# A change to a kernel

A Trainium2 kernel in Tile. Each change is traced through the code before it is run; then its result is given, and at the end why.

## The inputs

From the reference program:

~~~python
kernel_name = 'mk_prb_d1_jaxref_r4_0970cb'
_drawn_inputs = setup_inputs
def setup_inputs(seed: int=0):
    np.random.seed(seed)
    _w = jnp.asarray
    def _L0_attn_setup():
        import jax, jax.numpy as jnp
        import numpy as np
        B, L, D = (2, 512, 256)
        H, HD = (16, 64)
        LD = 64
        key = jax.random.key(seed)
        ks = jax.random.split(key, 6)
        s = lambda fan_in: 1.0 / np.sqrt(fan_in)
        x_bld = jax.random.normal(ks[0], (B, L, D), dtype=jnp.float32)
        Wq = jax.random.normal(ks[1], (D, H, HD), dtype=jnp.float32) * s(D)
        Wkv_down = jax.random.normal(ks[2], (D, LD), dtype=jnp.float32) * s(D)
        Wk_up = jax.random.normal(ks[3], (LD, H, HD), dtype=jnp.float32) * s(LD)
        Wv_up = jax.random.normal(ks[4], (LD, H, HD), dtype=jnp.float32) * s(LD)
        Wout = jax.random.normal(ks[5], (H, HD, D), dtype=jnp.float32) * s(H * HD)
        return {'x_bld': x_bld, 'Wq': Wq, 'Wkv_down': Wkv_down, 'Wk_up': Wk_up, 'Wv_up': Wv_up, 'Wout': Wout}
    _L0_attn_in = _L0_attn_setup()
    def _L0_ffn_setup():
        import jax, jax.numpy as jnp
        import numpy as np
        D_MODEL = 256
        key = jax.random.key(seed)
        k_x, k_w, k_a1, k_a2 = jax.random.split(key, 4)
        x = jax.random.normal(k_x, (4, 512, D_MODEL), dtype=jnp.float32)
        weight = jax.random.normal(k_w, (D_MODEL, D_MODEL), dtype=jnp.float32) * 0.02
        aux_weight1 = jax.random.normal(k_a1, (D_MODEL, D_MODEL), dtype=jnp.float32) * 0.02
        aux_weight2 = jax.random.normal(k_a2, (D_MODEL, D_MODEL), dtype=jnp.float32) * 0.02
        bias = jnp.zeros((D_MODEL,), dtype=jnp.float32)
        return {'x': x, 'weight': weight, 'aux_weight1': aux_weight1, 'aux_weight2': aux_weight2, 'bias': bias}
    _L0_ffn_in = _L0_ffn_setup()
    _d = {'L0_attn_x_bld': _L0_attn_in['x_bld'], 'L0_attn_Wq': _L0_attn_in['Wq'], 'L0_attn_Wkv_down': _L0_attn_in['Wkv_down'], 'L0_attn_Wk_up': _L0_attn_in['Wk_up'], 'L0_attn_Wv_up': _L0_attn_in['Wv_up'], 'L0_attn_Wout': _L0_attn_in['Wout'], 'L0_ffn_weight': _L0_ffn_in['weight'], 'L0_ffn_aux_weight1': _L0_ffn_in['aux_weight1'], 'L0_ffn_aux_weight2': _L0_ffn_in['aux_weight2'], 'L0_ffn_bias': _L0_ffn_in['bias']}
    _x0 = _d['L0_attn_x_bld']
    _d['L0_attn_x_bld'] = jax.random.normal(jax.random.fold_in(jax.random.key(seed), 1), (8, 1024, 256), dtype=_x0.dtype)
    del _x0
    return _d
def setup_inputs(seed=0):
    import zlib
    import numpy as np
    out = dict(_drawn_inputs(seed))
    spreads = {'L0_ffn_bias': (0.0, 0.1)}
    factors = {}
    for name, (base, spread) in spreads.items():
        noise = np.random.default_rng([zlib.crc32(name.encode()), seed]).standard_normal(out[name].shape)
        drawn = base * np.exp(spread * noise) if base else spread * noise
        out[name] = jnp.asarray(drawn.astype(out[name].dtype))
    for name, factor in factors.items():
        out[name] = (out[name] * factor).astype(out[name].dtype)
    return out
~~~

## The kernel

This version passes the check below. Parts that the changes do not touch are left out, as marked.

~~~python
import math
from contextlib import ExitStack, nullcontext
import concourse.bass as bass
import concourse.tile as tile
from concourse import mybir
from concourse.masks import make_identity
from concourse._compat import with_exitstack
F32 = mybir.dt.float32
FR = mybir.dt.float32r
F16 = mybir.dt.float16
BF = mybir.dt.bfloat16
I32 = mybir.dt.int32
AF = mybir.ActivationFunctionType
ALU = mybir.AluOpType
AX = mybir.AxisListType
PSUM = bass.MemoryType.PSUM
EPS = 1e-5
POOL_LO = 0.95
HI_DVE = 256
MAN = []
XPB = 2
AB = 2
SB = 2
PB = 4
HB = 4
TB = 4
YB = 2
QB = 2
NM = 4
YN = 4
YTB = 2
MOVE = "sync"
TU = (7.5, 14.5)
# ... lines 34 to 39 stand in the diff
VSC = 64.0
@with_exitstack
def kernel_body(
    ctx: ExitStack,
    tc: tile.TileContext,
    x: bass.AP,
    wq: bass.AP,
    wdown: bass.AP,
    wkup: bass.AP,
    wvup: bass.AP,
    wout: bass.AP,
    fw: bass.AP,
    fa1: bass.AP,
    fa2: bass.AP,
    fbias: bass.AP,
    out: bass.AP,
):
    nc = tc.nc
    B, L, D = x.shape
    H = wq.shape[1]
    NP = H // 2
    NQ, NY = min(NM, NP), min(YN, NP)
    NG = NP // NY
    NB = L // 128
    NT = L // 512
    assert D == 256 and wq.shape[2] == 64 and wdown.shape[1] == 64
    const = ctx.enter_context(tc.tile_pool(name="const", bufs=1))
    ident = const.tile([128, 128], F32, name="ident")
    make_identity(nc, ident)
    mask = const.tile([128, 1024], BF, name="mask")
    nc.gpsimd.memset(mask, 0.0)
    nc.gpsimd.affine_select(
        out=mask[:, 896:1024],
        in_=mask[:, 896:1024],
        pattern=[[-1, 128]],
        compare_op=ALU.is_ge,
        fill=-3.0e38,
        base=0,
        channel_multiplier=1,
    )
    GH = const.tile([128, 2, NP, 128], F16, name="GH")
    GL = const.tile([128, 2, NP, 128], F16, name="GL")
    VOH = const.tile([128, NP, 256], F16, name="VOH")
    VOL = const.tile([128, NP, 256], F16, name="VOL")
    WDH = const.tile([128, 2, 128], F16, name="WDH")
    WDL = const.tile([128, 2, 128], F16, name="WDL")
    W3H = const.tile([128, 2, 256], F16, name="W3H")
    W3L = const.tile([128, 2, 256], F16, name="W3L")
    BI = const.tile([2, 256], FR, name="BI")
    ON2 = const.tile([2, 128], FR, name="ON2")
    nc.gpsimd.memset(ON2.bitcast(F32), 1.0)
    IT = const.tile([128, 1], F32, name="IT")
    IS = const.tile([128, 1], F32, name="IS")
    T8 = const.tile([128, 1], F32, name="T8")
    OM = const.tile([128, 1], F32, name="OM")
    TS = const.tile([128, 1], F32, name="TS")
# ... lines 96 to 131 stand in the diff
        )
        yield
        nc.vector.tensor_scalar(
            r.bitcast(I32), r.bitcast(I32), -1, 0x5F3759DF, ALU.mult, ALU.add
        )
        nc.vector.tensor_scalar(v, v, -0.5, None, ALU.mult)
        yield
        for _ in range(3):
            nc.vector.tensor_tensor(w, r, r, ALU.mult)
            yield
            nc.vector.tensor_tensor(w, w, v, ALU.mult)
            yield
            nc.vector.scalar_tensor_tensor(r, w, 1.5, r, ALU.add, ALU.mult)
            yield
        nc.vector.tensor_scalar(r, r, XSC, None, ALU.mult)
# ... lines 147 to 161 stand in the diff
            yield
        xhl = sp.tile([128, 2, 4, 256], F16, tag="xhl", name="xhl", bufs=1)
        XN[b, T] = xp.tile([128, 2, 4, 2, 128], F16, tag="xN", name="xN")
        nc.scalar.copy(xhl[:, 0, :, :], xn)
        yield
        nc.vector.tensor_tensor(xhl[:, 1, :, :], xn, xhl[:, 0, :, :], ALU.subtract)
        nc.sync.dma_start(
            XN[b, T].rearrange("p s k a t -> p (s k a) t"),
            xhl.rearrange("p s k d -> p (s k d)"),
# ... lines 171 to 234 stand in the diff
                pt[:, a * 128 : (a + 1) * 128],
                wd[:, a, :, :].rearrange("p r c -> p (r c)"),
                ident,
# ... lines 238 to 251 stand in the diff
        nc.vector.tensor_tensor(di, di, eG[:, 2:3], ALU.subtract)
        nc.vector.tensor_scalar(di, di, 1, None, ALU.arith_shift_right)
        nc.vector.tensor_scalar(di, di, -(1 << 23), None, ALU.bitwise_and)
# ... lines 255 to 369 stand in the diff
            CKL[b] = xp.tile([64, L], F16, tag="ckl", name="ckl")
            VV[b] = xp.tile([128, NB, 130], F16, tag="vv", name="vv")
            nc.gpsimd.memset(VV[b], 1.0)
        ckh, ckl, vv = CKH[b], CKL[b], VV[b]
        xH, xL = XN[b, T][:, 0, :, :, :], XN[b, T][:, 1, :, :, :]
        cs = slice(T * 512, (T + 1) * 512)
        ps = ps_x.tile([128, 4, 128], F32, tag="px", name="psc")
        n = 0
        for w_, x_ in ((WDH, xH), (WDH, xL), (WDL, xH)):
            for a in range(2):
                nc.tensor.matmul(
                    ps, w_[:, a, :], x_[:, :, a, :], start=(n == 0), stop=(n == 5)
                )
                n += 1
        pf = ps.rearrange("p k t -> p (k t)")
        nc.scalar.activation(ckh[:, cs], pf, AF.Identity, scale=IT)
        nc.vector.scalar_tensor_tensor(
            ckl[:, cs], pf[0:64, :], IT[0:64, :], ckh[0:64, cs], ALU.mult, ALU.subtract
        )
        yield
        vt = sp.tile([128, 512], F16, tag="vt", name="vt", bufs=1)
        nc.scalar.activation(vt, pf, AF.Identity, scale=IS)
        nc.vector.scalar_tensor_tensor(
            vt[64:128, :], pf[64:128, :], IS[64:128, :], vt[64:128, :], ALU.mult, ALU.subtract
        )
        v2 = sp.tile([128, 4, 2, 64], F16, tag="v2", name="v2", bufs=1)
        nc.sync.dma_start(v2.rearrange("p j t c -> p j (t c)"), vt, transpose=True)
        yield
        yield
        nc.vector.tensor_copy(
            vv[:, T * 4 : T * 4 + 4, :].rearrange("p j (t c) -> p j t c", c=65)[:, :, :, 0:64],
            v2,
        )
    def ffn(b, T, ii):
        xH, xL = XN[b, T][:, 0, :, :, :], XN[b, T][:, 1, :, :, :]
        ps = ps_x.tile([128, 256], F32, tag="px", name="psf")
        n = 0
        for x_, w_ in ((xH, W3H), (xL, W3H), (xH, W3L)):
            for a in range(2):
                nc.tensor.matmul(
                    ps, x_[:, ii, a, :], w_[:, a, :], start=(n == 0), stop=False
                )
                n += 1
        nc.tensor.matmul(ps, ON2, BI, start=False, stop=True)
        th = sp.tile([128, 256], F32, tag="th", name="th", bufs=2)
        nc.scalar.activation(th, ps, AF.Tanh, scale=TS)
        xs = xb[b][:, T * 4 + ii, :]
        nc.gpsimd.tensor_tensor(xs, xs, th, ALU.add)
    def proj_q(b, T, p):
        xH, xL = XN[b, T][:, 0, :, :, :], XN[b, T][:, 1, :, :, :]
        g = p // NQ
        if p % NQ == 0:
            QX[b, T, g] = [
                hp.tile([128, NQ, 512], F16, tag=f"q{i}", name=f"q{i}", bufs=QB)
                for i in range(3)
            ]
        q0, q1, qt = QX[b, T, g]
        ps = ps_x.tile([128, 4, 128], F32, tag="px", name="psq")
        n = 0
        for w_, x_ in ((GH, xH), (GH, xL), (GL, xH)):
            for a in range(2):
                nc.tensor.matmul(
                    ps, w_[:, a, p, :], x_[:, :, a, :], start=(n == 0), stop=(n == 5)
                )
                n += 1
        split(q0[:, p % NQ, :], qt[:, p % NQ, :], ps.rearrange("p k t -> p (k t)"), T8)
        if p % NQ == NQ - 1:
            getattr(nc, MOVE).dma_start(q1[0:64, :, :], q0[64:128, :, :])
            getattr(nc, MOVE).dma_start(q1[64:128, :, :], qt[64:128, :, :])
            getattr(nc, MOVE).dma_start(q0[64:128, :, :], qt[0:64, :, :])
        yield
    GROUPS = (
        [(((0, 0), (1, 128), (2, 384), (3, 768)), ((3, 2), (1, 0)))],
        [
            (((4, 0), (7, 640)), ((4,), (7,))),
            (((5, 0), (6, 768)), ((5,), (6,))),
        ],
    )
    class Group:
        pass
    def scores(unit, h, gi):
        b, T, p = unit
        q = QX[b, T, p // NQ][h]
# ... lines 453 to 456 left out
        k.width = sum((i + 1) * 128 for i, _ in pieces)
        k.P = pp.tile([128, 1664], F32, tag="P", name="P", bufs=PB)
        for ti, tl in enumerate(tiles):
            ps = ps_s.tile([128, 1024], F32, tag="ps", name="pss")
            nm = sp.tile([128, 2], F32, tag="nm", name="nm", bufs=8)
            for a, i in enumerate(tl):
                n = (i + 1) * 128
                qs = slice((i % 4) * 128, (i % 4 + 1) * 128)
                v = ps[:, a * 512 : a * 512 + n]
                for c in range(0, n, 512):
                    e = min(c + 512, n)
                    nc.tensor.matmul(
                        v[:, c:e], q[:, p % NQ, qs], CKH[b][:, c:e], start=True, stop=False
                    )
                    nc.tensor.matmul(
                        v[:, c:e], q[0:64, p % NQ, qs], CKL[b][:, c:e], start=False, stop=True
                    )
            for a, i in enumerate(tl):
                n = (i + 1) * 128
                v = ps[:, a * 512 : a * 512 + n]
                nc.vector.tensor_tensor_reduce(
# ... lines 478 to 482 left out
                    op0=ALU.add,
# ... lines 484 to 488 left out
            yield ti, len(tiles)
        W = k.width
        hl = pp.tile([128, 2, 1664], F16, tag="hl", name="hl", bufs=HB)
        k.t = pp.tile([128, 26, 128], F16, tag="hlt", name="hlt", bufs=TB)
# ... lines 493 to 495 left out
        nc.scalar.copy(hi[:, :wh], k.P[:, :wh])
# ... lines 497 to 499 left out
        nc.gpsimd.tensor_tensor(lo[:, :wp_], k.P[:, :wp_], hi[:, :wp_], ALU.subtract)
        if wp_ < W:
            nc.vector.tensor_tensor(lo[:, wp_:], k.P[:, wp_:W], hi[:, wp_:], ALU.subtract)
# ... lines 503 to 505 left out
        fifo.append(k)
    accs = {}
    fifo = []
    todo = []
    def weighted(k, i, o):
        b, T, p = k.unit
        vv = VV[b]
        key = (k.unit, k.h)
        if key not in accs:
            accs[key] = [ps_a.tile([128, 4, 66], F32, tag="acc", name="acc"), 0]
        rec = accs[key]
        acc = rec[0]
        ii = i % 4
        for j in range(i + 1):
            hi = k.t[:, o // 128 + j, :]
            lo = k.t[:, k.nb + o // 128 + j, :]
            f = rec[1] == 0
            rec[1] += 1
            l = rec[1] == 16 * T + 10
            nc.tensor.matmul(acc[:, ii, 0:65], hi, vv[:, j, 0:65], start=f, stop=False)
            nc.tensor.matmul(acc[:, ii, 0:64], hi, vv[:, j, 65:129], start=False, stop=False)
            nc.tensor.matmul(acc[:, ii, 0:65], lo, vv[:, j, 0:65], start=False, stop=l)
        if l:
            g = p // NY
            if (b, T, g) not in Y:
                Y[b, T, g] = hp.tile([128, 4, 2 * NY, 64], F32, tag="y", name="y", bufs=YB)
            rl = sp.tile([128, 4], F32, tag="rl", name="rl", bufs=2)
            nc.vector.reciprocal(rl, acc[:, :, 64])
            nc.vector.tensor_tensor(
                Y[b, T, g][:, :, 2 * (p % NY) + k.h, :],
                acc[:, :, 0:64],
                rl.unsqueeze(2).to_broadcast([128, 4, 64]),
                ALU.mult,
            )
            del accs[key]
            done[b, T, g] = done.get((b, T, g), 0) + 1
    def halve(b, T, g, ii, yt):
        yf = Y[b, T, g][:, ii, :, :].rearrange("p h c -> p (h c)")
        ps = ps_x.tile([128, NY, 128], F32, tag="px", name="psy")
        for k in range(NY):
            nc.tensor.transpose(ps[:, k, :], yf[:, k * 128 : (k + 1) * 128], ident)
        nc.scalar.copy(yt[:, 0, :, :], ps)
        nc.vector.tensor_tensor(yt[:, 1, :, :], ps, yt[:, 0, :, :], ALU.subtract)
    def posts(k):
        hidx, g = divmod(k, NG)
        b, T = halves[hidx]
        yts = []
        for step in range(5):
            if step < 4:
                yts.append(hp.tile([128, 2, NY, 128], F16, tag="yt", name="yt", bufs=YTB))
                halve(b, T, g, step, yts[-1])
                yield
            if step == 0:
                continue
            y0, i = yts[step - 1], T * 4 + step - 1
            po = ps_x.tile([128, 256], F32, tag="px", name="pso")
            n = 0
            for p in range(NY):
                for a, w_ in ((0, VOH), (0, VOL), (1, VOH)):
                    nc.tensor.matmul(
                        po,
                        y0[:, a, p, :],
                        w_[:, g * NY + p, :],
                        start=(n == 0),
                        stop=(n == 3 * NY - 1),
                    )
                    n += 1
            xs = xb[b][:, i, :]
            nc.vector.scalar_tensor_tensor(xs, po, OM, xs, ALU.mult, ALU.add)
            if hidx == len(halves) - 1 and g == NG - 1:
                nc.sync.dma_start(out[b, i * 128 : (i + 1) * 128, :], xs)
            yield
        if hidx < len(halves) - 1 and g == NG - 1:
            nc.sync.dma_start(
                out[b, T * 512 : (T + 1) * 512, :].rearrange("(k p) d -> p k d", p=128),
                xb[b][:, T * 4 : T * 4 + 4, :],
            )
    units = [(b, T, p) for b in range(B) for T in range(NT) for p in range(NP)]
    halves = [(b, T) for b in range(B) for T in range(NT)]
    NU = len(units)
    done = {}
# ... lines 587 to 598 stand in the diff
    for b_, T_, p_ in units:
        tu.append(tu[-1] + TU[T_])
    class Stream:
        def __init__(self, make, at, cost, need=None):
            self.make, self.at, self.cost, self.need = make, at, cost, need
            self.u, self.k, self.g, self.total = 0, 0, None, len(at) - 1
        def pos(self):
            u = self.u
            if u == self.total:
                return self.at[u]
            return self.at[u] + (self.at[u + 1] - self.at[u]) * min(0.999, self.k / self.cost(u))
        def to(self, target):
            while self.u < self.total and self.pos() < target - 1e-6:
                if self.g is None:
                    if self.need:
                        self.need(self.u)
                    self.g = self.make(self.u)
                try:
                    self.k += next(self.g) or 1
                except StopIteration:
                    self.g = None
                    self.u += 1
                    self.k = 0
    NPREP = lambda i: 14 + (NSTAT if halves[i][1] == 0 else 0)
# ... lines 623 to 633 stand in the diff
            todo.extend((k, i, o) for i, o in k.pieces)
        n = -(-len(todo) // (steps - step))
        for _ in range(n):
            weighted(*todo.pop(0))
    seqs = []
    sprep.to(1)
    ET = mybir.EngineType
    man = (
        tc.manual_schedule(engines={getattr(ET, e) for e in MAN}) if MAN else nullcontext()
    )
    with man:
# ... lines 645 to 653 stand in the diff
                for gi in range(ng):
                    for ti, nt in scores(units[u], h, gi):
# ... lines 656 to 663 stand in the diff
                            sprep.to(
                                hidx
                                + 1
                                + min(1.0, max(0.0, hf - PREP_FROM) / (PREP_BY - PREP_FROM))
                            )
                        products(ti, nt, LAG)
# ... lines 670 to 675 stand in the diff
    "L0_attn_Wq",
    "L0_attn_Wkv_down",
    "L0_attn_Wk_up",
    "L0_attn_Wv_up",
    "L0_attn_Wout",
    "L0_ffn_weight",
    "L0_ffn_aux_weight1",
    "L0_ffn_aux_weight2",
    "L0_ffn_bias",
]
_OUTS = [((8, 1024, 256), "float32")]
def kernel(**inputs):
    import numpy as _np
    import concourse.bacc as _bacc
    import concourse.tile as _tile
    from concourse import mybir as _mybir
    from concourse.bass_utils import run_bass_kernel_spmd as _run
    nc = _bacc.Bacc("TRN2", target_bir_lowering=False, num_devices=1)
    arrays, args = {}, []
    for name in _INS:
        a = _np.ascontiguousarray(inputs[name])
        arrays[f"in_{name}_dram"] = a
        args.append(
            nc.dram_tensor(
                f"in_{name}_dram", a.shape, _mybir.dt.from_np(a.dtype), kind="ExternalInput"
            ).ap()
        )
    for i, (shape, dtype) in enumerate(_OUTS):
        dt = _mybir.dt.from_np(_np.dtype(dtype))
        args.append(nc.dram_tensor(f"out_{i}_dram", shape, dt, kind="ExternalOutput").ap())
    with _tile.TileContext(nc, schedule_with_timeline_sim=True) as tc:
        kernel_body(tc, *args)
    r = _run(nc, [arrays], core_ids=[0])
    got = tuple(r.results[0][f"out_{i}_dram"] for i in range(len(_OUTS)))
    return got[0]
~~~

## The check

Each version is built for the chip and then run in the instruction-level simulator with its race detector on. The run must end, and the outputs must be finite and agree with the reference within bounds. A version can fail by a data race, a semaphore race, a deadlock, NaN or inf, wrong values, a read of memory that it has not written, or a refusal by the build. The simulator fills memory that was never written with NaN and refuses most reads of bytes that still belong to an earlier tile. Tile gives a tile its slot at its first write; tiles of one tag take their slots in the order in which the code first writes them, while other ready work may be reordered; a deadlock over slots is found when the kernel is built. The race detector takes semaphore waits and drains, with what follows from them, as order. Queue order serves between TensorE's matmuls and transposes, except in the row-tile case below; on another engine it does not order a compute instruction's write after an earlier compute instruction's read, whatever the distance. It also counts as data races, when nothing orders them, two engines on one PSUM bank and 32-partition quadrant, reads included; two matmuls from different row tiles of one tiling mode into one bank and quadrant; and two Pool instructions in which different Q7 cores both read or both write the same 16 partitions, the cores being counted from each operand's start partition. A wait on an engine's compute instruction covers its earlier compute instructions. Most reads of SBUF or PSUM bytes last written under another tensor's name are refused, padding included.

## Change 1, to the kernel above

~~~diff
--- before.py
+++ after.py
@@ -34,6 +34,7 @@
 AHEAD_Q = 40.0
 LAG = 4
 POST_BY = 0.6
+REST_BY = 3.0
 PREP_FROM = 0.05
 PREP_BY = 0.45
 XSC = 256.0
@@ -96,36 +97,56 @@
     def split(hi, lo, src, scale):
         nc.scalar.activation(hi, src, AF.Identity, scale=scale)
         nc.vector.scalar_tensor_tensor(lo, src, scale, hi, ALU.mult, ALU.subtract)
+    ones16 = const.tile([16, 128], F32, name="ones16")
+    nc.gpsimd.memset(ones16, 1.0)
+    def col(name, n=1, dt=F32):
+        return const.tile([128, n], dt, name=name)
+    def mag(dst, src):
+        nc.vector.tensor_reduce(dst, src, AX.X, ALU.max, apply_absolute_value=True)
+    def powers(m, n, name):
+        t = col(f"{name}t", n)
+        nc.vector.tensor_scalar(t, m, 2.0 ** -40, 2.0 ** 40, ALU.max, ALU.min)
+        e = col(f"{name}e", n, I32)
+        nc.vector.tensor_scalar(e, t.bitcast(I32), 0x7F800000, None, ALU.bitwise_and)
+        iv = col(f"{name}i", n)
+        nc.vector.tensor_scalar(iv.bitcast(I32), e, -1, 254 << 23, ALU.mult, ALU.add)
+        return e.bitcast(F32), e, iv
+    def times(dst, a_, b_, c_):
+        nc.vector.tensor_scalar(dst, a_, b_, c_, ALU.mult, ALU.mult)
+    def blocks_of_two(bd, pk):
+        nc.scalar.copy(bd[0:64, 0:64], pk[0:64, :])
+        nc.vector.tensor_copy(bd[64:128, 64:128], pk[64:128, :])
+        return bd
     xp = ctx.enter_context(tc.tile_pool(name="xp", bufs=2))
     sp = ctx.enter_context(tc.tile_pool(name="sp", bufs=4))
     ps_x = ctx.enter_context(tc.tile_pool(name="ps_x", bufs=XPB, space=PSUM))
     xb, xn_s, CKH, CKL, VV, XN, QX, Y = {}, {}, {}, {}, {}, {}, {}, {}
-    def stats(b):
+    def load(b):
         t = xp.tile([128, NB, 256], F32, tag="x", name="xb")
         xb[b] = t
+        nh = NB // 2
         for h in range(2):
-            nh = NB // 2
             nc.sync.dma_start(
                 t[:, h * nh : (h + 1) * nh, :],
                 x[b, h * nh * 128 : (h + 1) * nh * 128, :].rearrange(
                     "(n p) d -> p n d", p=128
                 ),
             )
-        for _ in range(4):
-            yield
+    def stats(b, i0, n):
+        t = xb[b]
         st = sp.tile([128, NB, 6], F32, tag="bst", name="st", bufs=2)
-        mv = sp.tile([128, NB, 2], F32, tag="mv", name="mv", bufs=2)
-        for i in range(NB):
-            nc.vector.bn_stats(st[:, i, :], t[:, i, :])
-            yield
-        for i in range(NB):
+        mv = sp.tile([128, NB, 2], F32, tag="mv", name="mv", bufs=3)
+        for i in range(n):
+            nc.vector.bn_stats(st[:, i, :], t[:, i0 + i, :])
+            yield
+        for i in range(n):
             nc.vector.bn_aggr(mv[:, i, :], st[:, i, :])
         yield
-        v = sp.tile([128, NB], F32, tag="v", name="v", bufs=2)
-        r = sp.tile([128, NB], F32, tag="r", name="r", bufs=2)
-        w = sp.tile([128, NB], F32, tag="w", name="w", bufs=2)
-        xn_s[b] = (mv, r)
-        nc.vector.tensor_scalar(v, mv[:, :, 1], EPS, None, ALU.add)
+        tl = lambda name: sp.tile([128, NB], F32, tag=name, name=name, bufs=3)[:, 0:n]
+        v, r, w = tl("v"), tl("r"), tl("w")
+        for i in range(n):
+            xn_s[b, i0 + i] = (mv[:, i, 0:1], r[:, i : i + 1])
+        nc.vector.tensor_scalar(v, mv[:, 0:n, 1], EPS, None, ALU.add)
         yield
         nc.vector.tensor_scalar(
             r.bitcast(I32), v.bitcast(I32), 1, None, ALU.arith_shift_right
@@ -147,15 +168,13 @@
         yield
     NSTAT = 4 + NB + 1 + 3 + 10
     def prep_x(b, T):
-        mv, r = xn_s[b]
         xn = sp.tile([128, 4, 256], F32, tag="xn", name="xn", bufs=1)
         for k in range(4):
             i = T * 4 + k
             nc.vector.tensor_scalar(
                 xn[:, k, :],
                 xb[b][:, i, :],
-                mv[:, i, 0:1],
-                r[:, i : i + 1],
+                *xn_s[b, i],
                 ALU.subtract,
                 ALU.mult,
             )
@@ -171,64 +190,64 @@
             transpose=True,
         )
         yield
-    for _ in stats(0):
-        pass
-    for _ in prep_x(0, 0):
-        pass
     with tc.tile_pool(name="wst", bufs=1) as ws, tc.tile_pool(
         name="wrot", bufs=3
     ) as wr, tc.tile_pool(name="wps", bufs=8 - XPB, space=PSUM) as wp:
         wd = ws.tile([128, 2, 2, 64], F32, name="wd")
         wqs = ws.tile([128, 2, H * 64], F32, name="wqs")
         wks = ws.tile([128, H * 64], F32, name="wks")
-        wvs = ws.tile([64, H * 64], F32, name="wvs")
-        wos = ws.tile([128, NP, 256], F32, name="wos")
-        fws = ws.tile([128, 2, 256], F32, name="fws")
-        a1s = ws.tile([128, 2, 256], F32, name="a1s")
-        a2s = ws.tile([128, 2, 256], F32, name="a2s")
-        bs = ws.tile([1, 256], F32, name="bs")
         for r in range(2):
             nc.scalar.dma_start(wd[:, :, r, :], wdown.rearrange("(a p) c -> p a c", p=128))
         for a in range(2):
             nc.scalar.dma_start(
                 wqs[:, a, :], wq[a * 128 : (a + 1) * 128].rearrange("p h k -> p (h k)")
             )
+        xb[0] = xp.tile([128, NB, 256], F32, tag="x", name="xb")
+        nh = NB // 2
+        load_half = lambda h: nc.sync.dma_start(
+            xb[0][:, h * nh : (h + 1) * nh, :],
+            x[0, h * nh * 128 : (h + 1) * nh * 128, :].rearrange("(n p) d -> p n d", p=128),
+        )
+        load_half(0)
         for r in range(2):
             nc.sync.dma_start(
                 wks[r * 64 : r * 64 + 64, :], wkup.rearrange("c h k -> c (h k)")
             )
-        nc.sync.dma_start(wvs, wvup.rearrange("c h k -> c (h k)"))
-        nc.sync.dma_start(wos, wout.rearrange("(p h) k o -> (h k) p o", h=2))
-        nc.scalar.dma_start(fws, fw.rearrange("(a p) d -> p a d", p=128))
-        nc.scalar.dma_start(a1s, fa1.rearrange("(a p) d -> p a d", p=128))
-        nc.scalar.dma_start(a2s, fa2.rearrange("(a p) d -> p a d", p=128))
-        nc.sync.dma_start(bs, fbias.rearrange("(a d) -> a d", a=1))
-        ones16 = ws.tile([16, 128], F32, name="ones16")
-        nc.gpsimd.memset(ones16, 1.0)
-        def col(name, n=1, dt=F32):
-            return ws.tile([128, n], dt, name=name)
-        def mag(dst, src):
-            nc.vector.tensor_reduce(dst, src, AX.X, ALU.max, apply_absolute_value=True)
-        def over_partitions(m, n, name):
-            p1 = wp.tile([16, 128], F32, tag="wp", name=f"{name}p1")
+        load_half(1)
+        for _ in stats(0, 0, nh):
+            pass
+        for _ in prep_x(0, 0):
+            pass
+        def over_partitions(m, n, name, pool=wp, tag="wp"):
+            p1 = pool.tile([16, 128], F32, tag=tag, name=f"{name}p1")
             nc.tensor.transpose(p1[0:n, :], m, ident)
-            m1 = ws.tile([16, 1], F32, name=f"{name}m1")
+            m1 = const.tile([16, 1], F32, name=f"{name}m1")
             nc.vector.tensor_reduce(m1[0:n, :], p1[0:n, :], AX.X, ALU.max)
-            dg = ws.tile([16, 16], F32, name=f"{name}dg")
+            dg = const.tile([16, 16], F32, name=f"{name}dg")
             nc.vector.tensor_scalar(dg[0:n, 0:n], ident[0:n, 0:n], m1[0:n, :], None, ALU.mult)
-            p2 = wp.tile([128, 16], F32, tag="wp", name=f"{name}p2")
+            p2 = pool.tile([128, 16], F32, tag=tag, name=f"{name}p2")
             nc.tensor.matmul(p2[:, 0:n], ones16[0:n, :], dg[0:n, 0:n], start=True, stop=True)
             return p2[:, 0:n]
-        def powers(m, n, name):
-            t = col(f"{name}t", n)
-            nc.vector.tensor_scalar(t, m, 2.0 ** -40, 2.0 ** 40, ALU.max, ALU.min)
-            e = col(f"{name}e", n, I32)
-            nc.vector.tensor_scalar(e, t.bitcast(I32), 0x7F800000, None, ALU.bitwise_and)
-            iv = col(f"{name}i", n)
-            nc.vector.tensor_scalar(iv.bitcast(I32), e, -1, 254 << 23, ALU.mult, ALU.add)
-            return e.bitcast(F32), e, iv
-        def times(dst, a_, b_, c_):
-            nc.vector.tensor_scalar(dst, a_, b_, c_, ALU.mult, ALU.mult)
+        bdk = [ws.tile([128, 128], F32, name=f"bdk{i}") for i in range(4)]
+        for t in bdk:
+            nc.gpsimd.memset(t, 0.0)
+        def stage(p):
+            cs = slice(p * 128, (p + 1) * 128)
+            pq = wp.tile([128, 256], F32, tag="wp", name="pq")
+            for a in range(2):
+                nc.tensor.transpose(pq[:, a * 128 : (a + 1) * 128], wqs[:, a, cs], ident)
+            wqt = wr.tile([128, 256], F32, name="wqt")
+            nc.scalar.copy(wqt, pq)
+            pk = wp.tile([128, 64], F32, tag="wp", name="pk")
+            nc.tensor.transpose(pk, wks[0:64, cs], ident[:64, :64])
+            return wqt, blocks_of_two(bdk[p % 4], pk)
+        def product(p, wqt, bk):
+            pg = wp.tile([128, 2, 128], F32, tag="wp", name="pg")
+            for a in range(2):
+                nc.tensor.matmul(
+                    pg[:, a, :], wqt[:, a * 128 : (a + 1) * 128], bk, start=True, stop=True
+                )
+            return pg
         pt = wp.tile([128, 256], F32, tag="wp", name="pt")
         for a in range(2):
             nc.tensor.transpose(
@@ -238,14 +257,19 @@
             )
         m3 = col("m3", 3)
         mag(m3[:, 0:1], pt)
-        mag(m3[:, 1:2], wks)
         mq2 = col("mq2", 2)
         for a in range(2):
             mag(mq2[:, a : a + 1], wqs[:, a, :])
+        mag(m3[:, 1:2], wks)
         nc.vector.tensor_reduce(m3[:, 2:3], mq2, AX.X, ALU.max)
         g3 = over_partitions(m3, 3, "g3")
+        staged = [stage(0)]
         sc, ec, ic = powers(m3[:, 0:2], 2, "pc")
         sG, eG, iG = powers(g3, 3, "pg")
+        wds, gs = col("wds"), col("gs")
+        times(gs, iG[:, 1:2], iG[:, 2:3], 2.0 ** 7)
+        nc.vector.tensor_scalar(wds, iG[:, 0:1], 2.0 ** 13, None, ALU.mult)
+        split(WDH, WDL, wd.rearrange("p a r c -> p a (r c)"), wds)
         di = col("di", 1, I32)
         nc.vector.tensor_tensor(di, ec[:, 0:1], ec[:, 1:2], ALU.subtract)
         nc.vector.tensor_scalar(di, di, 127 << 23, None, ALU.add)
@@ -255,115 +279,105 @@
         tau, itau = col("tau"), col("itau")
         nc.vector.tensor_scalar(tau.bitcast(I32), di, 127 << 23, None, ALU.add)
         nc.vector.tensor_scalar(itau.bitcast(I32), di, -1, 127 << 23, ALU.mult, ALU.add)
-        wds, gs = col("wds"), col("gs")
-        nc.vector.tensor_scalar(wds, iG[:, 0:1], 2.0 ** 13, None, ALU.mult)
-        times(gs, iG[:, 1:2], iG[:, 2:3], 2.0 ** 7)
         times(IT, sG[:, 0:1], itau, 2.0 ** -13 / XSC)
         times(IS, sG[:, 0:1], ic[:, 0:1], 2.0 ** -13 / XSC * VSC)
         times(T8, sG[:, 1:2], sG[:, 2:3], 2.0 ** -7 / XSC / 8.0)
         nc.vector.tensor_scalar(T8, T8, tau, None, ALU.mult)
-        split(WDH, WDL, wd.rearrange("p a r c -> p a (r c)"), wds)
-        bdk = [ws.tile([128, 128], F32, name=f"bdk{i}") for i in range(4)]
-        bdv = [ws.tile([128, 128], F32, name=f"bdv{i}") for i in range(4)]
-        for t in bdk + bdv:
-            nc.gpsimd.memset(t, 0.0)
-        def blocks_of_two(bd, pk):
-            nc.scalar.copy(bd[0:64, 0:64], pk[0:64, :])
-            nc.vector.tensor_copy(bd[64:128, 64:128], pk[64:128, :])
-            return bd
-        def stage_t(p):
-            cs = slice(p * 128, (p + 1) * 128)
-            pq = wp.tile([128, 256], F32, tag="wp", name="pq")
-            for a in range(2):
-                nc.tensor.transpose(pq[:, a * 128 : (a + 1) * 128], wqs[:, a, cs], ident)
-            wqt = wr.tile([128, 256], F32, name="wqt")
-            nc.scalar.copy(wqt, pq)
-            pk = wp.tile([128, 64], F32, tag="wp", name="pk")
-            nc.tensor.transpose(pk, wks[0:64, cs], ident[:64, :64])
-            return wqt, blocks_of_two(bdk[p % 4], pk)
-        def stage_m(p, wqt, bk):
-            pg = wp.tile([128, 2, 128], F32, tag="wp", name="pg")
-            for a in range(2):
-                nc.tensor.matmul(
-                    pg[:, a, :], wqt[:, a * 128 : (a + 1) * 128], bk, start=True, stop=True
-                )
-            split(GH[:, :, p, :], GL[:, :, p, :], pg, gs)
-        staged = [stage_t(0)]
         for p in range(NP):
             if p + 1 < NP:
-                staged.append(stage_t(p + 1))
-            stage_m(p, *staged[p])
-        wvc = ws.tile([64, H * 64], F32, name="wvc")
-        nc.vector.tensor_scalar(wvc, wvs, sc[0:64, 0:1], 1.0 / VSC, ALU.mult, ALU.mult)
+                staged.append(stage(p + 1))
+            split(GH[:, :, p, :], GL[:, :, p, :], product(p, *staged[p]), gs)
+    hp = ctx.enter_context(tc.tile_pool(name="hp", bufs=2))
+    pp = ctx.enter_context(tc.tile_pool(name="pp", bufs=4))
+    ps_s = ctx.enter_context(tc.tile_pool(name="ps_s", bufs=SB, space=PSUM))
+    ps_a = ctx.enter_context(tc.tile_pool(name="ps_a", bufs=AB, space=PSUM))
+    wrest = ctx.enter_context(tc.tile_pool(name="wrest", bufs=1))
+    fws = wrest.tile([128, 2, 256], F32, name="fws")
+    a1s = wrest.tile([128, 2, 256], F32, name="a1s")
+    a2s = wrest.tile([128, 2, 256], F32, name="a2s")
+    bs = wrest.tile([1, 256], F32, name="bs")
+    bdv = [wrest.tile([128, 128], F32, name=f"bdv{i}") for i in range(2)]
+    for t in bdv:
+        nc.gpsimd.memset(t, 0.0)
+    wst = xp.tile([128, NB, 256], F32, tag="x", name="wst")
+    wvs = wst[0:64, 0 : H // 4, :].rearrange("p a c -> p (a c)")
+    wtt, t1 = wst[:, 4:6, :], wst[:, 6:8, :]
+    wos = hp.tile([128, NP, 256], F32, tag="y", name="wos", bufs=YB)
+    nc.sync.dma_start(wvs, wvup.rearrange("c h k -> c (h k)"))
+    nc.sync.dma_start(wos, wout.rearrange("(p h) k o -> (h k) p o", h=2))
+    nc.scalar.dma_start(fws, fw.rearrange("(a p) d -> p a d", p=128))
+    nc.scalar.dma_start(a1s, fa1.rearrange("(a p) d -> p a d", p=128))
+    nc.scalar.dma_start(a2s, fa2.rearrange("(a p) d -> p a d", p=128))
+    nc.sync.dma_start(bs, fbias.rearrange("(a d) -> a d", a=1))
+    def px(shape, name):
+        return ps_x.tile(shape, F32, tag="px", name=name)
+    def weights():
+        nc.vector.tensor_scalar(wvs, wvs, sc[0:64, 0:1], 1.0 / VSC, ALU.mult, ALU.mult)
+        yield
         m2 = col("m2", 2)
         nc.gpsimd.memset(m2, 0.0)
-        mag(m2[0:64, 0:1], wvc)
-        mag(m2[:, 1:2], wos.rearrange("p a o -> p (a o)"))
-        sV, eV, iV = powers(over_partitions(m2, 2, "g2"), 2, "pv")
+        mag(m2[0:64, 0:1], wvs)
+        yield
+        mw = col("mw", 2)
+        for g in range(2):
+            mag(mw[:, g : g + 1], wos[:, g * NP // 2 : (g + 1) * NP // 2, :].rearrange("p a o -> p (a o)"))
+            yield
+        nc.vector.tensor_reduce(m2[:, 1:2], mw, AX.X, ALU.max)
+        sV, eV, iV = powers(over_partitions(m2, 2, "g2", ps_x, "px"), 2, "pv")
         vos = col("vos")
         times(vos, iV[:, 0:1], iV[:, 1:2], 2.0 ** 7)
         times(OM, sV[:, 0:1], sV[:, 1:2], 2.0 ** -7)
-        def stage_v(p):
-            pk = wp.tile([128, 64], F32, tag="wp", name="pk")
-            nc.tensor.transpose(pk, wvc[:, p * 128 : (p + 1) * 128], ident[:64, :64])
-            return blocks_of_two(bdv[p % 4], pk)
-        staged = [stage_v(0)]
+        yield
         for p in range(NP):
-            if p + 1 < NP:
-                staged.append(stage_v(p + 1))
-            pv = wp.tile([128, 256], F32, tag="wp", name="pv")
-            nc.tensor.matmul(pv, staged[p], wos[:, p, :], start=True, stop=True)
+            pk = px([128, 64], "pk")
+            nc.tensor.transpose(pk, wvs[:, p * 128 : (p + 1) * 128], ident[:64, :64])
+            bd = blocks_of_two(bdv[p % 2], pk)
+            yield
+            pv = px([128, 256], "pv")
+            nc.tensor.matmul(pv, bd, wos[:, p, :], start=True, stop=True)
             split(VOH[:, p, :], VOL[:, p, :], pv, vos)
-        wtt = ws.tile([128, 2, 256], F32, name="wtt")
-        t1 = ws.tile([128, 2, 256], F32, name="t1")
-        w3 = ws.tile([128, 2, 256], F32, name="w3")
+            yield
         for a in range(2):
-            pw = wp.tile([128, 256], F32, tag="wp", name="pw")
+            pw = px([128, 256], "pw")
             for c in range(2):
                 nc.tensor.transpose(
                     pw[:, c * 128 : (c + 1) * 128], fws[:, c, a * 128 : (a + 1) * 128], ident
                 )
             nc.scalar.copy(wtt[:, a, :], pw)
-        for e in range(2):
-            p1 = wp.tile([128, 256], F32, tag="wp", name="p1")
-            for a in range(2):
-                nc.tensor.matmul(
-                    p1,
-                    a1s[:, a, e * 128 : (e + 1) * 128],
-                    wtt[:, a, :],
-                    start=(a == 0),
-                    stop=(a == 1),
-                )
-            nc.scalar.copy(t1[:, e, :], p1)
-        for c in range(2):
-            p3 = wp.tile([128, 256], F32, tag="wp", name="p3")
+        yield
+        for lhs, rhs, dst, name in ((a1s, wtt, t1, "p1"), (t1, a2s, wtt, "p3")):
             for e in range(2):
-                nc.tensor.matmul(
-                    p3,
-                    t1[:, e, c * 128 : (c + 1) * 128],
-                    a2s[:, e, :],
-                    start=(e == 0),
-                    stop=(e == 1),
-                )
-            nc.scalar.copy(w3[:, c, :], p3)
+                ps = px([128, 256], name)
+                for a in range(2):
+                    nc.tensor.matmul(
+                        ps,
+                        lhs[:, a, e * 128 : (e + 1) * 128],
+                        rhs[:, a, :],
+                        start=(a == 0),
+                        stop=(a == 1),
+                    )
+                nc.scalar.copy(dst[:, e, :], ps)
+            yield
         m1 = col("m1")
-        mag(m1, w3.rearrange("p a f -> p (a f)"))
-        sW, eW, iW = powers(over_partitions(m1, 1, "g1"), 1, "pw")
+        mag(m1, wtt.rearrange("p a f -> p (a f)"))
+        yield
+        sW, eW, iW = powers(over_partitions(m1, 1, "g1", ps_x, "px"), 1, "pw")
         w3s = col("w3s")
         nc.vector.tensor_scalar(w3s, iW, 2.0 ** 13, None, ALU.mult)
         nc.vector.tensor_scalar(TS, sW, 2.0 ** -13 / XSC, None, ALU.mult)
-        split(W3H, W3L, w3, w3s)
-        bsc = ws.tile([1, 256], F32, name="bsc")
-        times(bsc, bs, iW[0:1, :], 2.0 ** 13 * XSC)
-        bhl = ws.tile([1, 2, 256], FR, name="bhl")
-        nc.scalar.copy(bhl[:, 0, :], bsc)
-        nc.vector.tensor_tensor(bhl[:, 1, :], bsc, bhl[:, 0, :].bitcast(F32), ALU.subtract)
+        split(W3H, W3L, wtt, w3s)
+        yield
+        times(bs, bs, iW[0:1, :], 2.0 ** 13 * XSC)
+        bhl = const.tile([1, 2, 256], FR, name="bhl")
+        nc.scalar.copy(bhl[:, 0, :], bs)
+        nc.vector.tensor_tensor(bhl[:, 1, :], bs, bhl[:, 0, :].bitcast(F32), ALU.subtract)
         for r in range(2):
             nc.sync.dma_start(BI[r : r + 1, :].bitcast(F32), bhl[:, r, :].bitcast(F32))
-    hp = ctx.enter_context(tc.tile_pool(name="hp", bufs=2))
-    pp = ctx.enter_context(tc.tile_pool(name="pp", bufs=4))
-    ps_s = ctx.enter_context(tc.tile_pool(name="ps_s", bufs=SB, space=PSUM))
-    ps_a = ctx.enter_context(tc.tile_pool(name="ps_a", bufs=AB, space=PSUM))
+        yield
+        for ii in range(4):
+            ffn(0, 0, ii)
+            yield
+    NREST = 5 + 2 * NP + 1 + 2 + 1 + 1 + 1 + 4
     def prep_c(b, T):
         if T == 0:
             CKH[b] = xp.tile([128, L], F16, tag="ckh", name="ckh")
@@ -587,12 +601,17 @@
     def prep(hidx):
         b, T = halves[hidx]
         if T == 0 and b:
-            yield from stats(b)
+            load(b)
+            for _ in range(4):
+                yield
+            yield from stats(b, 0, NB)
+        if hidx == 1:
+            yield from stats(0, NB // 2, NB // 2)
         if hidx:
             yield from prep_x(b, T)
         yield from prep_c(b, T)
         yield
-        for ii in range(4):
+        for ii in range(4 if hidx else 0):
             ffn(b, T, ii)
             yield
     tu = [0.0]
@@ -623,11 +642,13 @@
     NPOST = 8
     sprep = Stream(prep, list(range(len(halves) + 1)), NPREP)
     tq = [tu[u // NQ * NQ] - AHEAD_Q - (NQ - 1 - u % NQ) * TU[units[u][1]] for u in range(NU)]
+    tq[0:NQ] = [tu[u] - 4.0 for u in range(NQ)]
     tq.append(tu[NU])
     for u in range(NU - 1, -1, -1):
         tq[u] = min(tq[u], tq[u + 1])
     sq = Stream(lambda u: proj_q(*units[u]), tq, lambda u: 1, lambda u: sprep.to(u // NP + 1))
     spost = Stream(posts, list(range(len(halves) * NG + 1)), lambda i: NPOST)
+    srest = Stream(lambda u: weights(), [0, 1], lambda u: NREST)
     def products(step, steps, lag):
         while fifo and (lag < 0 or fifo[0].seq <= len(seqs) - lag):
             k = fifo.pop(0)
@@ -645,9 +666,8 @@
         for u in range(NU):
             hidx, p = divmod(u, NP)
             T = units[u][1]
-            sq.to(tq[u // NQ * NQ + NQ] if u // NQ * NQ + NQ <= NU else tq[NU])
-            while sq.u < u // NQ * NQ + NQ:
-                sq.to(tq[sq.u] + 1.0)
+            while sq.u < (u // NQ * NQ + NQ if u >= NQ else u + 1):
+                sq.to(tq[sq.u + 1] + 1e-3)
             ng = len(GROUPS[T])
             s = 0
             for h in range(2):
@@ -656,8 +676,11 @@
                         s += 1
                         f = s / (2 * ng * nt)
                         sq.to(tu[u] + (tu[u + 1] - tu[u]) * f)
+                        srest.to(min(1.0, (u + f) / REST_BY))
                         hf = (p + f) / NP
                         gy = u // NY
+                        if gy:
+                            srest.to(1.0)
                         if gy and done.get(halves[(gy - 1) // NG] + ((gy - 1) % NG,), 0) == 2 * NY:
                             spost.to(gy - 1 + min(1.0, (u % NY + f) / NY / POST_BY))
                         if hidx + 1 < len(halves):
@@ -670,6 +693,7 @@
                     seqs.append(0)
                     fifo[-1].seq = len(seqs)
         products(0, 1, -1)
+        srest.to(1.0)
         spost.to(len(halves) * NG)
 _INS = [
     "L0_attn_x_bld",
~~~

### Trace

1. Hunks in order.
- `REST_BY = 3.0` is new.
- `ones16`, `col`, `mag`, `powers`, `times` and `blocks_of_two` move out; `col` now allocates in `const`. `stats` splits into `load(b)` and `stats(b, i0, n)`, with `mv`, `v`, `r`, `w` at three slots.
- `prep_x` reads `*xn_s[b, i]`.
- Setup loads `xb[0]` in halves, runs `stats(0, 0, 4)` and `prep_x(0, 0)`, then builds WDH/WDL and GH/GL in `wst`, `wrot` and `wps`.
- The other weights use `wrest`, an "x" slot (`wst`), a "y" slot (`wos`) and "px" banks. The generator `weights()` now writes OM, VOH/VOL, TS, W3H/W3L and BI, then calls `ffn(0, 0, ii)`.
- `prep` calls `load`, runs `stats(0, 4, 4)` when `hidx == 1`, and skips ffn when `hidx == 0`.
- `tq[0:NQ]` is overridden before the minimum pass, and the stream `srest` is added.
- The main loop changes its `sq` catch-up and adds `srest.to` calls.

2. PSUM. `ps_x` has 2 banks, `ps_s` has 2 slots of 4096 bytes (4 banks), and `ps_a` has 2. That makes 8, as before. `wps` closes before `ps_s` and `ps_a` open. The new px tiles are each at most 1 KiB and fit one bank. `weights()` drains pk, pv, pw, p1 and p3 before the next yield. `over_partitions` needs two banks at most: p1 is read by the reduce, and p2 is read by `powers`. No px tile is held by a suspended generator.

3. SBUF sum, in bytes per partition, for the printed tiles.
- const: 512 + 2048 + 8192 + 8192 + 1024 + 2048 + 1024 + 512, plus ones16 512 and bhl 2048, gives 26112, plus roughly 400 of small columns.
- xp: 16384 + 8192 + 4096 + 4096 + 4160 = 36928.
- sp: 4096 + 4096 + 1024 + 1024 + 2048, plus about 960, gives about 13248.
- hp: 24576 + 16384 + 4096 = 45056.
- pp: 3 × 26624 = 79872.
- wrest: 6144 + 1024 + 1024 = 8192.
- The total is about 209800. The Trainium skill's SBUF page gives about 208 KiB usable. About 3 KiB remains; padding of small columns would take perhaps 1 to 2 KiB of it. Left-out lines may add a tile, so this stays a mild risk.

4. Borrowed slots. `wst` is [128, 8, 256] F32, 8192 bytes, the same as xb. Its views are chunks 0:4 (wvs), 4:6 (wtt) and 6:8 (t1), which are disjoint. The DMA fills partitions 0 to 63 of chunks 0:4, and only `wvs` reads them. `wos` is 8 × 256 × 4 = 8192 bytes, equal to Y's 4 × 8 × 64 × 4. The third "y" tile is Y[0,0,1], written around unit 6, and `REST_BY` has `weights()` finished in unit 2. The third "x" tile is xb[1] in prep(2). These close if the other streams run where the loop suggests, so the streams' positions need computing.

5. Half-batch statistics. Setup fills `xn_s[0, 0..3]`, and `prep_x(0, 0)` reads i = 0..3. `prep(1)` fills 4..7 before `prep_x(0, 1)` reads them. `v` is written by `mv[:, 0:n, 1]` with width n = 4, and all later operands are sliced to n. This closes.

6. `bdv` has two blocks: even and odd p alternate. The copies for p+2 come after the matmul of p in code, on the same tile, so Tile tracks the write after read. The zero corners come from the gpsimd memset and are never overwritten. In the p3 stage, `wtt` is overwritten after both p1 matmuls have read it, and t1 supplies the operand. The bias scaling `times(bs, bs, ...)` is in place with equal patterns. All are closed by tracked dependencies.

7. The `tq` arithmetic. B = 8 and L = 1024, so NT = 2, NP = 8 and NQ = 4. Units 0..7 are T = 0 and 8..15 are T = 1. With `TU = (7.5, 14.5)`, tu[4] = 30, tu[8] = 60 and tu[12] = 118. From `tu[u // NQ * NQ] - AHEAD_Q - (NQ - 1 - u % NQ) * TU[...]`:
- tq[4..7] = -32.5, -25, -17.5, -10.
- tq[8] = 60 - 40 - 43.5 = -23.5, tq[9] = -9, tq[10] = 5.5.
- The override sets tq[0..3] = -4, 3.5, 11, 18.5.
- The backward pass `tq[u] = min(tq[u], tq[u + 1])` gives tq[7] = tq[6] = -23.5, tq[5] = -25, tq[4] = -32.5, and tq[0..3] = -32.5. The override has no effect.

8. Walk of unit 0. The loop `while sq.u < u + 1` calls `sq.to(-32.499)`. Units 0..4 sit at -32.5, so all five run, and `sq.u` becomes 5. The need calls are `sprep.to(1)`, already met. Then `scores` yields its first of nt = 2 tiles with ng = 1, so f = 1/4. The call `sq.to(tu[0] + 7.5 * 0.25)` has target 1.875. Units 5, 6, 7, 8 and 9 have positions -25, -23.5, -23.5, -23.5 and -9, all below it; unit 10 at 5.5 stops the stream.

9. Question: what does unit 8 pull in? Its need is `lambda u: sprep.to(u // NP + 1)`, which is `sprep.to(2)`. `Stream.to` runs while `self.u < self.total` and pos < 2. The position inside prep(1) is capped at 1.999, so prep(1) runs to its StopIteration. Its body is `stats(0, 4, 4)`, `prep_x(0, 1)`, `prep_c(0, 1)` and then `for ii in range(4 if hidx else 0): ffn(b, T, ii)`. With hidx = 1, four ffn calls are emitted.

10. Who has written ffn's operands by then? ffn multiplies by `W3H` and `W3L`, adds `ON2` × `BI`, and scales by `TS`. ON2 is memset. W3H and W3L are written only by `split(W3H, W3L, wtt, w3s)`, TS only by `nc.vector.tensor_scalar(TS, sW, ...)`, and BI only by the two DMAs after it. All stand inside `weights()`. The stream `srest` is first advanced by `srest.to(min(1.0, (u + f) / REST_BY))`, the line after the `sq.to` of step 8. No earlier line calls `next` on it. Setup before the loop runs only `sprep.to(1)`, that is prep(0), which now emits no ffn.

11. Could Tile repair this by reordering? Dependencies follow the traced order: ffn(0, 1) reads W3H before any traced write, so no read-after-write edge exists; the later `split` becomes a write after that read. No other instruction fills these const tiles. The old version also pulled prep(1) this early, but it had written W3H, TS and BI in setup before the loop. That order is what the change removes.

12. Remaining places. The q tiles of group (0, 1, 0) are third under QB = 2 and wait for units 0..3's scores. Px tiles of proj_q(8) and (9) wait with them, and `weights()` queues behind. The scores, products and acc of units 0..3 need no px tile and no "y" slot beyond Y[0,0,0], so no cycle appears. VOH, VOL and OM are read only in `posts`, which follow `if gy: srest.to(1.0)`; they are written by then.

13. Weighing. The space sum is close but fits on printed tiles, and the borrowed slots close. The certain fault is that the four ffn calls of half (0, 1) read W3H, W3L, BI and TS before any write. It depends on no schedule. The forecast is a refused read of memory never written; if it were only carried through, NaN would follow in the output, and a stall on an unplaced tile is a lesser chance.

Verdict before the run: it reads memory that it has not written, or goes out of bounds (chance of passing: 5 in 100).

### Result

The version read memory that it had not written, or went out of bounds.

~~~text
RuntimeError: Attempt to read data for sbuf tensor W3H_74 (id: 14) accessed memory that's uninitialized
~~~

## Trying a fix

Steps 9 to 11 found this: `W3H_74` is W3H, which `ffn(0, 1, ii)` reads before `weights()` splits it. W3L, BI and TS share the slip. A repair must finish `srest` before any ffn in `prep`, whichever stream pulled it; `ffn` itself would re-enter `weights()`.

~~~diff
--- before.py
+++ after.py
@@ -612,4 +612,6 @@
         yield from prep_c(b, T)
         yield
+        if hidx:
+            srest.to(1.0)
         for ii in range(4 if hidx else 0):
             ffn(b, T, ii)
~~~

All of `weights()` is now traced before the first ffn of prep(1), so W3H, W3L, BI and TS have writers. `srest` exists by then, and `weights()` never calls `sprep`. Its px tiles now precede those of proj_q(8), which wait on a third q slot, so slot order gets easier. No tile is added. The inert `tq` override stays, as `q1` needs all four projections. A hidden value error remains possible, but the pass is likely. Chance of passing: 87 in 100.

The patched version passed the check.

The pass confirms the ordering cure; the patched version was not run on a chip. It gives up the spread to `REST_BY`: all of `weights()` is emitted in unit 0, so the loop's later `srest.to` calls do nothing. In the forecast, "inert" is false: the override lifts tq[0..3] from -62.5 through -40 to -32.5, and the catch-up loop therefore traces all four projections before unit 0's scores. "A third q slot" is false too: QB = 2, so a third tile waits for a freed slot. "Must finish `srest`" asks more than the fault needs: `weights()` has only to be driven past its DMAs into BI before the first ffn of prep(1).

## Why change 1 failed

The rule comes from the check: bytes must be written before most reads of them; and Tile by itself, in straight code like this, orders a read only after a write traced before it. Before the change, setup wrote these tiles ahead of the loop, so the early call was harmless. By the code's order a chip would be harmed too: half (0, 1) would multiply by whatever SBUF held. Not run there.

The trace in hindsight. Steps 9 and 10 decided it, and they hold.

Step 2 is false in "No px tile is held by a suspended generator". `prep_c` yields after it writes `ckl`, and only then reads the px tile through `pf` for `vt`, so a suspended `prep_c` holds one px bank. The patched version keeps this, so it was not the fault.

Step 7 is false in "The override has no effect". Without it tq[0..3] would be -62.5, -55, -47.5 and -40; with it the minimum pass gives -32.5 for all four.

Step 8 is false in "`sq.u` becomes 5". Unit 4 stops suspended after its yield at -32.5 + 7.5 × 0.999 = -25.0075, so `sq.u` is 4. Its "unit 10 at 5.5 stops the stream" is also false: unit 9 stops suspended at 5.4855, and unit 10 is not reached.

Step 3 guessed the padding and rested on printed tiles. The patched version keeps these tiles, and its pass settles the space doubt and the borrowed slots of step 4 for the build and simulator. The run showed no second fault.

To carry over. When setup writes move into a lazily advanced generator, find the earliest call, including `need` callbacks of other streams, that can emit a reader, and check that the generator has been driven past the write by then.
